# A change to a kernel

A Trainium2 kernel in raw Bass for eight cores. Each change is traced through the code before it is run; then its result is given, and at the end why.

## The inputs

From the reference program:

~~~python
kernel_name = 'mk_prb_d1_jaxref_1024_5ca4b2'
~~~

The reference program's inputs, by name, type and shape, before any split over the cores:

~~~text
L0_attn_x: float32 [4, 4096, 1024]
L0_attn_w_qkv: float32 [3072, 1024]
L0_attn_b_qkv: float32 [3072]
L0_attn_w_g1: float32 [64, 1024]
L0_attn_b_g1: float32 [64]
L0_attn_w_g2: float32 [1024, 64]
L0_attn_b_g2: float32 [1024]
L0_attn_w_out: float32 [1024, 1024]
L0_attn_b_out: float32 [1024]
L0_attn_ln_g: float32 [1024]
L0_attn_ln_b: float32 [1024]
L0_ffn_Wfc_s: float32 [1024, 4096]
L0_ffn_bfc_s: float32 [4096]
L0_ffn_Wproj_s: float32 [4096, 1024]
L0_ffn_bproj_s: float32 [1024]
L0_ffn_Wr: float32 [1024, 8]
L0_ffn_Wfc: float32 [8, 1024, 4096]
L0_ffn_bfc: float32 [8, 4096]
L0_ffn_Wproj: float32 [8, 4096, 1024]
L0_ffn_bproj: float32 [8, 1024]
~~~

## The kernel

This version passes the check below. Parts that the changes do not touch are left out, as marked.

~~~python
import numpy as np
import ml_dtypes
import concourse.bass as bass
import concourse.mybir as mybir
from concourse.bass_utils import run_bass_kernel_spmd
F32 = mybir.dt.float32
BF16 = mybir.dt.bfloat16
I32 = mybir.dt.int32
U32 = mybir.dt.uint32
AF = mybir.ActivationFunctionType
ALU = mybir.AluOpType
AX = mybir.AxisListType
B, SEQ, H = 4, 4096, 1024
T = 2048
NT = 16
NE = 8
EPS = 1e-5
CAP = 576
COL = CAP // 2
MAXPASS = 32
CF_BFC = 82
S_BANKS = (6, 7, 0, 1, 2, 3, 4, 5)
QUAD = 32
PJ_A = (4, 5, 6, 7, 0)
PJ_B = (1, 2, 3, 4, 5)
def build_nc():
    nc = bass.Bass("TRN2", target_bir_lowering=False)
    def din(name, shape, dtype=F32):
        return nc.dram_tensor(name, shape, dtype, kind="ExternalInput").ap()
# ... lines 30 to 44 left out
    d_xn = nc.dram_tensor("xn_dram", [T, H], BF16, kind="Internal").ap()
    d_list = nc.dram_tensor("list_dram", [128 * 128, 1], I32, kind="Internal").ap()
    d_tab = nc.dram_tensor("pass_dram", [MAXPASS, 2], I32, kind="Internal").ap()
    d_list2 = nc.dram_tensor("extra_list_dram", [MAXPASS, 128], I32, kind="Internal").ap()
    d_xo = nc.dram_tensor("extra_xn_dram", [MAXPASS, 128, H], BF16, kind="Internal").ap()
    d_y = nc.dram_tensor("y_dram", [NE * CAP + 1, H], F32, kind="Internal").ap()
    d_yo = nc.dram_tensor("y_extra_dram", [MAXPASS * 128 + 1, H], F32, kind="Internal").ap()
    d_out = nc.dram_tensor("out", [T, H], F32, kind="ExternalOutput").ap()
    BASE = 16512
    def A(name, shape, dtype, off):
        return nc.alloc_sbuf_tensor_at(name, shape, dtype, offset=BASE + off).ap()
    acc = [A(f"acc{i}", [128, H], F32, 4096 * i) for i in range(NT)]
    xs = [A(f"xs{i}", [128, H], F32, 4096 * i) for i in range(8)]
    ekT = [A(f"ekT{i}", [128, 8 * 512], BF16, 32768 + 8192 * i) for i in range(2)]
    vb = [A(f"vb{i}", [128, 4 * H], BF16, 49152 + 8192 * i) for i in range(2)]
    xnT = A("xnT", [128, 8 * T], BF16, 65536)
    RING = 98304
# ... lines 62 to 69 left out
    HB = 131072
# ... lines 71 to 74 left out
    RT = HB + 16384
    oneA = A("oneA", [128, 32 * 128], BF16, 0)
    oneB = A("oneB", [128, 32 * 256], BF16, 8192)
    lg_m1 = A("lg_m1", [128, 16], F32, RT)
    lg_m2 = A("lg_m2", [128, 16], F32, RT + 64)
    lg_d = A("lg_d", [128, 16], F32, RT + 128)
    lg_e = A("lg_e", [128, 16], F32, RT + 192)
    lg_den = A("lg_den", [128, 16], F32, RT + 256)
    lg_r = A("lg_r", [128, 32], F32, RT + 320)
    lg_eq = A("lg_eq", [128, 128], F32, RT + 512)
    lg_sc = A("lg_sc", [128, 128], F32, RT + 1024)
    oh1 = A("oh1", [128, 128], F32, RT + 1536)
    oh2 = A("oh2", [128, 128], F32, RT + 2048)
    lg2 = A("lg2", [128, 128], F32, RT + 2560)
    omask = A("omask", [128, 128], BF16, RT + 3072)
    tot = [A(f"tot{i}", [128, 24 * 8], F32, RT + 3584 + 768 * i) for i in range(2)]
    pos = A("pos", [128, 128], F32, RT + 5120)
    possel = A("possel", [128, 128], F32, RT + 5632)
    posk = A("posk", [128, 32], F32, RT + 6144)
    expk = A("expk", [128, 32], F32, RT + 6272)
    slf = [A(f"slf{i}", [128, 32], F32, RT + 6400 + 128 * i) for i in range(4)]
    inside = A("inside", [128, 32], F32, RT + 6912)
    sli = [A(f"sli{i}", [128, 32], I32, RT + 7040 + 128 * i) for i in range(3)]
    tb_n = A("tb_n", [128, 8], F32, RT + 7424)
    tb_g = A("tb_g", [128, 8], F32, RT + 7456)
    tb_i = A("tb_i", [128, 8], I32, RT + 7488)
    tb_f = A("tb_f", [128, 8], F32, RT + 7520)
    tb_ov = A("tb_ov", [128, 8], F32, RT + 7552)
    tb_c = [A(f"tb_c{i}", [128, 16], F32, RT + 7616 + 64 * i) for i in range(2)]
    tb_e = A("tb_e", [128, MAXPASS], F32, RT + 7744)
    tb_s = A("tb_s", [128, MAXPASS], F32, RT + 7872)
    tb_col = A("tb_col", [128, MAXPASS], F32, RT + 8000)
    tb_le = A("tb_le", [128, MAXPASS * 8], F32, RT + 8256)
    tb_lp = A("tb_lp", [128, MAXPASS * 8], F32, RT + 9280)
    s_sb = A("s_sb", [128, 512], F32, 163840)
    bvc = A("bvc", [128, 512], F32, 165888)
    xh = [A(f"xh{i}", [128, H], BF16, 163840 + 2048 * i) for i in range(2)]
    xnoT = [A(f"xnoT{i}", [128, 8 * 512], BF16, 167936 + 8192 * i) for i in range(2)]
    th = [A(f"th{i}", [128, 8 * 256], F32, 167936 + 8192 * i) for i in range(2)]
    ub = [A(f"ub{i}", [128, 128], F32, 184320 + 512 * i) for i in range(8)]
    brow_a = A("brow_a", [128, H], F32, 163840)
    brow_b = A("brow_b", [128, H], F32, 185344)
    ektm = [A(f"ektm{i}", [128, H], BF16, 184320 + 2048 * i) for i in range(4)]
    xnb = [A(f"xnb{i}", [128, H], BF16, 192512 + 2048 * i) for i in range(4)]
    xgT = A("xgT", [128, 8 * CAP], BF16, 167936)
    yst = [A(f"yst{i}", [128, 512], F32, 177152 + 2048 * i) for i in range(4)]
    bprow = A("bprow", [128, H], F32, 185344)
    xgs = [A(f"xgs{i}", [128, H], BF16, 190464 + 2048 * i) for i in range(5)]
    yg = [A(f"yg{i}", [128, H], F32, 167936 + 4096 * i) for i in range(4)]
    cursor = [200704]
    def C(name, shape, dtype, size):
        off = cursor[0]
        cursor[0] += (size + 31) // 32 * 32
        return A(name, shape, dtype, off)
    cf = C("packed_f32_sb", [128, CF_BFC + (NE + 1) * 32], F32, (CF_BFC + (NE + 1) * 32) * 4)
    bq_sb, bk_sb, bg2_sb, lng, lnb, revi = [cf[:, 8 * i:8 * i + 8] for i in range(6)]
    lane = cf[:, 48:49]
    bg1_sb = cf[0:64, 49:50]
    pit = cf[:, 50:50 + MAXPASS]
    bfc = cf[:, CF_BFC:CF_BFC + (NE + 1) * 32]
    ch = C("packed_bf16_sb", [128, 3 * 128], BF16, 768)
    ident, upper, iota = [ch[:, 128 * i:128 * i + 128] for i in range(3)]
    ones16 = C("ones16", [128, 128], BF16, 256)
    wr_sb = C("wr_sb", [128, 64], BF16, 128)
    wg1_sb = C("wg1_sb", [128, 512], BF16, 1024)
    wg2_sb = C("wg2_sb", [64, H], BF16, 2048)
    lgt = C("lgt", [128, 128], F32, 512)
    idx = C("idx", [128, 128], I32, 512)
    slots = C("slots", [128, 32], I32, 128)
    lcol = C("lcol", [128, 32], F32, 128)
    lrow = C("lrow", [128, 32], F32, 128)
    zrow = C("zrow", [8, 128], F32, 512)
    gsel = C("gsel", [128, 32], F32, 128)
    kmax = C("kmax", [128, 9 * 8], F32, 288)
    kbm = C("kbm", [128, 64], F32, 256)
    knb = C("knb", [128, 64], F32, 256)
    kz = C("kz", [128, 64], F32, 256)
    kdm = C("kdm", [128, 64], F32, 256)
    ksc = C("ksc", [128, 64], F32, 256)
    zsum = [C(f"zsum{i}", [128, 8], F32, 32) for i in range(2)]
    ztmp = C("ztmp", [128, 8], F32, 32)
    zinv = C("zinv", [128, 8], F32, 32)
    xst = [C(f"xst{i}", [128, 12], F32, 64) for i in range(4)]
    xmv = [C(f"xmv{i}", [128, 8], F32, 32) for i in range(2)]
# ... lines 159 to 175 left out
    otab = C("otab", [1, 2], I32, 32)
    oidx = C("oidx", [128, MAXPASS], I32, 4 * MAXPASS)
    obfc = C("obfc", [128, 32], F32, 128)
    assert cursor[0] <= 212864, cursor[0]
    psum = nc.alloc_psum_tensor("ps", [128, 8 * 512], F32).ap()
    def bank(b, n=512):
        return psum[:, b * 512:b * 512 + n]
    def bank16(b):
        return psum[:, b * 512:(b + 1) * 512].bitcast(BF16)
    def v3(ap, w):
        return ap.rearrange("p (c w) -> p c w", w=w)
    sem = nc.alloc_semaphore
    s_first = sem("first_constants_in")
    s_const = sem("constants_in")
    s_bv = sem("v_bias_in")
    s_half = sem("affine_rows_halved")
    s_set = sem("constants_set")
    s_x = [sem(f"x_tile{i}_in") for i in range(8)]
    s_xst = [sem(f"xn_tile{i}_stored") for i in range(4)]
    s_wr = sem("router_weights_in")
    s_wk = [sem(f"wk{i}_in") for i in range(4)]
    s_wv = [sem(f"wv{i}_in") for i in range(2)]
    s_wg = sem("gate_weights_in")
    s_wq = sem("wq_in")
    s_wo = sem("wo_in")
    s_vec = sem("vector_steps")
    s_act = sem("scalar_steps")
    s_pool = sem("gpsimd_steps")
    s_stat = sem("x_stats")
    s_rstd = sem("x_rstd")
    s_nmr = sem("x_shift")
    s_xn = sem("x_normalised")
    s_xtr = sem("xn_turned")
    s_xev = sem("xn_turned_copied")
    s_lg = sem("logits_made")
    s_lgc = sem("logits_copied")
    s_kmm = sem("k_tiles")
    s_vmm = sem("v_tiles")
    s_nb = sem("k_maxima")
    s_exp = sem("k_exponentials")
    s_vcp = sem("v_copied")
    s_ektr = sem("ek_turned")
    s_ekev = sem("ek_turned_copied")
    s_smm = sem("kv_products")
    s_sup = sem("kv_sums")
    s_dm = sem("k_max_steps")
    s_sc = sem("kv_rescales")
    s_kv = sem("kv_ready")
    s_rd = sem("router_difference")
    s_re = sem("router_exponential")
    s_mask = sem("expert_mask")
    s_pos = sem("positions_made")
    s_posc = sem("positions_taken")
    s_slot = sem("slots_ready")
    s_yz = sem("zero_row_stored")
    s_one = sem("list_selectors_made")
    s_lst = sem("lists_summed")
    s_idx = sem("lists_ready")
    s_ls = sem("lists_stored")
    s_tab = sem("pass_table")
    s_br = sem("bias_rows_in")
    s_brow = sem("bias_row_summed")
    s_badd = sem("bias_row_added")
    s_kz = sem("kv_cleared")
    s_xr = [sem(f"x_again{g}") for g in range(4)]
    s_qmm = sem("q_tiles")
    s_qact = sem("q_activated")
    s_ghm = sem("gate_hidden_made")
    s_ghc = sem("gate_hidden_copied")
    s_ao = sem("attn_tiles")
    s_y0 = sem("attn_rsqrt_guess")
    s_rs = sem("attn_rsqrt")
    s_xh = sem("attn_normalised")
    s_gmm = sem("gate_tiles")
    s_gact = sem("gate_activated")
    s_xt = sem("attn_turned")
    s_u = sem("attn_affine")
    s_gt = sem("attn_gated")
    s_om = sem("out_halves")
    s_oev = sem("out_added")
    s_xg = [sem(f"tokens{j}_in") for j in range(5)]
    s_xgtr = sem("tokens_turned")
    s_xgev = sem("tokens_turned_copied")
    s_ring = [sem(f"ring{r}_in") for r in range(4)]
# ... lines 260 to 296 left out
        def __init__(self, eng, s):
            self.eng, self.s, self.n = eng, s, 0
        def step(self, ins):
            ins.then_inc(self.s, 1)
            self.n += 1
        def settle(self):
            if self.n:
                self.eng.wait_ge(self.s, self.n)
# ... lines 305 to 311 left out
                eng.wait_ge(s_spj, 32 * c + 16 * (k - 1))
        elif k < 8:
            eng.wait_ge(s_fc, 32 * e + 4 * (k + 1))
        elif k % 4 < 3:
            eng.wait_ge(s_pjs, 6 * e + 3 * ((k - 8) // 4) + k % 4 + 1)
        else:
            eng.wait_ge(s_pj, 8 * e + 4 * ((k - 8) // 4) + 4)
    def block_source(u):
        if u < 128:
            e, k = u // 16 + 1, u % 16
            return d_wfc[e, k] if k < 8 else d_wpj[e, k - 8]
        c, k = (u - 128) // 4, (u - 128) % 4
        return d_wfc[0, 2 * c + k] if k < 2 else d_wpj[0, 4 * (k - 2) + c]
    def turn_steps(g):
        return (4, 5, 6, 7) if g == 1 else (0, 2, 4, 6) if g < 7 else ()
    def v_part(g, o):
        return (o % 4, o // 4) if g == 0 else (o // 2, o % 2)
    def k_bank(g, j):
        return 2 + j % 4 if g == 0 else 2 + j % 2
    def out_bank(i, half):
        return 7 if half == 0 else 6 if i < 10 else 5
    def nmr_count(g, t):
        return 4 * g + t + 1 if g < 2 else g + 7
    def rows(ap, r0, n):
        return ap[r0:r0 + n, :]
    def xn_target(i):
        if i < NT:
            return v3(xnT[:], T)[:, :, i * 128:(i + 1) * 128]
        return v3(xnoT[(i // 4) % 2][:], 512)[:, :, (i % 4) * 128:(i % 4) * 128 + 128]
    def xn_block(g, hc, t, n):
        if g < 4:
            c0 = hc * T + g * 512 + t * 128
            return xnT[:, c0:c0 + n]
        c0 = hc * 512 + t * 128
        return xnoT[g % 2][:, c0:c0 + n]
    def sync_program(eng):
        def load_x(i):
            eng.dma_start(xs[i % 8][:], rows(d_x, i * 128, 128)).then_inc(s_x[i % 8], 16)
        def store_xn(i):
            eng.wait_ge(s_xn, i + 1)
            eng.dma_start(rows(d_xn, i * 128, 128), xnb[i % 4][:]).then_inc(s_xst[i % 4], 16)
        for i in range(4):
            load_x(i)
        eng.dma_start(cf[:], d_cf).then_inc(s_const, 16)
        for i in range(4):
            store_xn(i)
        eng.wait_ge(s_wk[3], 16)
        for i in range(4, 8):
            load_x(i)
        for h in range(2):
            eng.dma_start(bvc[64 * h:64 * h + 64, :],
                          d_bv[h:h + 1, :].broadcast_to([64, 512])).then_inc(s_bv, 16)
        eng.wait_ge(s_wv[0], 16)
        for i in range(8, 12):
            load_x(i)
        for i in range(4, 24):
            if i < NT:
                store_xn(i)
            else:
                eng.wait_ge(s_xn, i + 1)
            load_x(i + 8)
        eng.wait_ge(s_xn, 32)
        eng.wait_ge(s_lst, 1)
        for i in range(8):
            eng.dma_start(acc[i][:], rows(d_x, i * 128, 128)).then_inc(s_xr[i // 4], 16)
        eng.wait_ge(s_smm, 64)
        for i in range(8, NT):
            eng.dma_start(acc[i][:], rows(d_x, i * 128, 128)).then_inc(s_xr[i // 4], 16)
        eng.wait_ge(s_idx, 1)
        eng.dma_start(d_list.rearrange("(p c) o -> p (c o)", c=128), idx[:]).then_inc(s_ls, 16)
        for e in range(NE):
            if e:
                eng.wait_ge(s_yev, 10 * e)
            else:
                eng.wait_ge(s_oev, 32)
            eng.dma_start(bprow[:], d_bpj[e + 1:e + 2, :].broadcast_to([128, H])
                          ).then_inc(s_bp, 16)
            for k in range(10 * e, 10 * e + 10):
                half, j = (k % 10) // 5, k % 5
                eng.wait_ge(s_yev, k + 1)
                n = 64 if j == 4 else 128
                r0 = e * CAP + j * 128
                eng.dma_start(
                    d_y[r0:r0 + n, half * 512:half * 512 + 512],
                    yst[k % 4][0:n, :]).then_inc(s_yst[k % 4], 16)
        eng.wait_ge(s_tab, 1)
        n_pass = eng.value_load(npass[0:1, 0:1])
        with eng.If(n_pass > 0):
            for b in range(4):
                eng.wait_ge(s_yst[b], 320)
            eng.wait_ge(s_pj, 64)
            eng.wait_ge(s_ls, 16)
            eng.dma_start(d_tab.rearrange("(a i) k -> a (i k)", a=1), tab[:]).then_inc(o_tab, 16)
            eng.wait_ge(o_tab, 16)
            eng.sem_inc(o_tab, -16)
            eng.wait_ge(o_zero, 1)
            eng.dma_start(d_list2, yst[0][0:MAXPASS, 0:128].bitcast(I32)).then_inc(o_yz, 16)
            eng.dma_start(d_yo[0:1, 0:512], yst[0][0:1, :]).then_inc(o_yz, 16)
            eng.dma_start(d_yo[0:1, 512:1024], yst[0][0:1, :]).then_inc(o_yz, 16)
            for n in range(2 * MAXPASS):
                eng.dma_start(
                    d_yo[1 + n // 2 * 128:129 + n // 2 * 128, n % 2 * 512:n % 2 * 512 + 512],
                    yst[0][:]).then_inc(o_yz, 16)
# ... lines 415 to 472 left out
    def gpsimd_program(eng):
# ... lines 474 to 482 left out
        def load_wk(i):
            eng.dma_start(wk_sb[:, i * 2048:(i + 1) * 2048],
                          d_wk[:, i * 2048:(i + 1) * 2048]).then_inc(s_wk[i], 16)
        def load_wv(i):
            eng.dma_start(wv_sb[:, i * 4096:(i + 1) * 4096],
                          d_wv[:, i * 4096:(i + 1) * 4096]).then_inc(s_wv[i], 16)
# ... lines 489 to 508 left out
        def fetch(u):
            if u >= 4:
                wait_block_used(eng, u - 4)
            eng.dma_start(ring[u % 4][:], block_source(u)).then_inc(s_ring[u % 4], 16)
        def gather(e, j):
            if e:
                eng.wait_ge(s_xgtr, 5 * e)
            eng.indirect_dma_start(
                out=xgs[j][:], out_offset=None, in_=d_xn,
                in_offset=bass.IndirectOffsetOnAxis(
                    idx[:, e * 16 + j:e * 16 + j + 1].bitcast(U32), 0)
            ).then_inc(s_xg[j], 16)
# ... lines 521 to 523 left out
        eng.wait_ge(s_xtr, 32)
        eng.wait_ge(s_smm, 64)
        for i in range(NT):
            r = i % 2
# ... lines 528 to 576 left out
        def gather_y(n):
            if n >= 4:
                eng.wait_ge(s_comb, n - 3)
            i, k = n // 2, n % 2
            eng.indirect_dma_start(
                out=yg[n % 4][:], out_offset=None, in_=d_y,
                in_offset=bass.IndirectOffsetOnAxis(
                    slots[:, 16 * k + i:16 * k + i + 1].bitcast(U32), 0)
            ).then_inc(s_yg[n % 4], 16)
# ... lines 586 to 603 left out
    def tensor_program(eng):
        logged = [0]
        turned = [0]
        def turn_x(i):
# ... lines 608 to 615 left out
            for hc in range(8):
                ins = eng.transpose(bank16(b)[:, hc * 128:(hc + 1) * 128],
                                    xnb[i % 4][:, hc * 128:(hc + 1) * 128], ident[:])
            ins.then_inc(s_xtr, 1)
            turned[0] = i + 1
        def logits(g, t):
            eng.wait_ge(s_xev, turned[0])
            if logged[0] == 0:
                eng.wait_ge(s_wr, 16)
            else:
                eng.wait_ge(s_lgc, logged[0])
            for hc in range(8):
                ins = eng.matmul(bank(0)[:, 0:8], xn_block(g, hc, t, 128),
                                 wr_sb[:, hc * 8:(hc + 1) * 8],
                                 start=(hc == 0), stop=(hc == 7))
            ins.then_inc(s_lg, 1)
            logged[0] += 1
        def k_tile(g, j):
            n = 8 * g + j
            if j == 0:
                eng.wait_ge(s_xev, 4 * (g + 1))
            if g == 0:
                eng.wait_ge(s_wk[j // 2], 16)
            if g:
                eng.wait_ge(s_exp, n - 1)
            elif j >= 4:
                eng.wait_ge(s_exp, j - 3)
            for hc in range(8):
                ins = eng.matmul(bank(k_bank(g, j)), wk_sb[:, j * H + hc * 128:j * H + hc * 128 + 128],
                                 xn_block(g, hc, 0, 512), start=(hc == 0), stop=(hc == 7))
            ins.then_inc(s_kmm, 1)
        def v_tile(g, o):
            n = 8 * g + o
            t, half = v_part(g, o)
            if g == 0 and o % 4 == 0:
                eng.wait_ge(s_wv[o // 4], 16)
            if n >= 2:
                eng.wait_ge(s_vcp, n - 1)
            else:
                eng.wait_ge(s_exp, 7 + o)
            for hc in range(8):
                ins = eng.matmul(bank(4 + o % 2), xn_block(g, hc, t, 128),
                                 wv_sb[:, half * 4096 + hc * 512:half * 4096 + hc * 512 + 512],
                                 start=(hc == 0), stop=(hc == 7))
            ins.then_inc(s_vmm, 1)
        def turn_ek(g, t):
            if g or t:
                eng.wait_ge(s_ekev, 4 * g + t)
            eng.wait_ge(s_exp, 8 * (g + 1))
            for c in range(8):
                ins = eng.transpose(
                    bank16(1)[:, c * 128:(c + 1) * 128],
                    ekT[g % 2][:, c * 512 + t * 128:c * 512 + t * 128 + 128], ident[:])
            ins.then_inc(s_ektr, 1)
        def kv_pair(g, c):
            if c == 0:
                eng.wait_ge(s_ekev, 4 * (g + 1))
                eng.wait_ge(s_vcp, 8 * (g + 1))
            if c % 4 == 0 and g:
                eng.wait_ge(s_sup, 2 * (g - 1) + c // 4 + 1)
            b, o = 6 + c // 4, (c % 4) * 128
            for t in range(4):
                ins = eng.matmul(bank(b)[:, o:o + 128], ektm[t][:, c * 128:(c + 1) * 128],
                                 vb[g % 2][:, t * H + c * 128:t * H + c * 128 + 128],
                                 start=(t == 0), stop=(t == 3))
            ins.then_inc(s_smm, 1)
        eng.wait_ge(s_first, 16)
        eng.wait_ge(s_set, 8)
        for t in range(4):
            turn_x(t)
        for j in range(8):
            k_tile(0, j)
            if j % 2:
                logits(0, j // 2)
        for o in range(8):
            v_tile(0, o)
            if o >= 5:
                turn_x(o - 1)
        turn_x(7)
        for g in range(1, 8):
            for j in range(8):
                if j in turn_steps(g):
                    turn_x(4 * (g + 1) + turn_steps(g).index(j))
                if g < 4 and j % 2:
                    logits(g, j // 2)
                if g == 5 and j == 1:
                    eng.wait_ge(s_mask, 1)
                    eng.wait_ge(s_xev, 25)
                    eng.matmul(bank(0)[:, 0:128], upper[:], omask[:], start=True, stop=True)
                    eng.matmul(bank(0)[:, 128:256], ones16[:], omask[:],
                               start=True, stop=True).then_inc(s_pos, 1)
                k_tile(g, j)
                if j < 4:
                    turn_ek(g - 1, j)
                else:
                    kv_pair(g - 1, 2 * (j - 4))
                    kv_pair(g - 1, 2 * (j - 4) + 1)
                v_tile(g, j)
                if g == 7:
                    if j == 0:
                        eng.wait_ge(s_xev, 32)
                    eng.wait_ge(s_one, 4 * (j + 1))
                    for n in range(4 * j, 4 * j + 4):
                        ins = eng.matmul(bank(0)[:, 0:256], oneA[:, n * 128:(n + 1) * 128],
                                         oneB[:, n * 256:(n + 1) * 256],
                                         start=(n == 0), stop=(n == 31))
        ins.then_inc(s_lst, 1)
        def q_tile(g, d, b):
            for hc in range(8):
                ins = eng.matmul(bank(b), wq_sb[:, d * H + hc * 128:d * H + hc * 128 + 128],
                                 xnT[:, hc * T + g * 512:hc * T + g * 512 + 512],
                                 start=(hc == 0), stop=(hc == 7))
            ins.then_inc(s_qmm, 1)
        def gate_tiles(u):
            m, c = u // 4, u % 4
            if u == 0:
                eng.wait_ge(s_sup, 15)
            elif u == 1:
                eng.wait_ge(s_sup, 16)
            elif u % 2 == 0 and 8 <= u < 28:
                eng.wait_ge(s_oev, u - 6)
            elif u % 2 and u >= 7:
                eng.wait_ge(s_oev, u - 6)
            else:
                eng.wait_ge(s_gact, 2 * (u - 1))
            eng.wait_ge(s_ghc, m // 2 + 1)
            for k in range(2):
                d = 2 * c + k
                ins = eng.matmul(bank(6 + u % 2)[:, k * 256:(k + 1) * 256],
                                 wg2_sb[:, d * 128:(d + 1) * 128],
                                 ghT[:, m * 256:(m + 1) * 256], start=True, stop=True)
            ins.then_inc(s_gmm, 1)
        eng.wait_ge(s_wq, 16)
        for j in range(8):
            if j < 2:
                eng.wait_ge(s_exp, 63 + j)
            else:
                eng.wait_ge(s_qact, j - 1)
            q_tile(0, j, 2 + j % 2)
            if j < 4:
                turn_ek(7, j)
            else:
                kv_pair(7, 2 * (j - 4))
                kv_pair(7, 2 * (j - 4) + 1)
        eng.wait_ge(s_wg, 32)
        for g in range(4):
            if g < 2:
                eng.wait_ge(s_vcp, 63 + g)
            else:
                eng.wait_ge(s_ghc, g - 1)
            for hc in range(8):
                ins = eng.matmul(bank(4 + g % 2)[0:64, :], wg1_sb[:, hc * 64:(hc + 1) * 64],
                                 xnT[:, hc * T + g * 512:hc * T + g * 512 + 512],
                                 start=(hc == 0), stop=(hc == 7))
            ins.then_inc(s_ghm, 1)
        for u in range(2):
            gate_tiles(u)
        def attn_tile(i):
            g, t = i // 4, i % 4
            eng.wait_ge(s_qact, 8 * (g + 1))
            if i == 0:
                eng.wait_ge(s_kv, 2)
                eng.wait_ge(s_idx, 1)
                eng.wait_ge(s_ekev, 32)
            elif i >= 2:
                eng.wait_ge(s_xh, i - 1)
            for c in range(8):
                o = 1024 * (i % 2) + c * 128
                ins = eng.matmul(psum[:, o:o + 128],
                                 qT[g % 2][:, c * 512 + t * 128:c * 512 + t * 128 + 128],
                                 kvbd[:, c * 128:(c + 1) * 128], start=True, stop=True)
            ins.then_inc(s_ao, 1)
        def turn_attn(i):
            eng.wait_ge(s_xh, i + 1)
            if i:
                eng.wait_ge(s_u, 8 * i)
            else:
                eng.wait_ge(s_ghc, 3)
            for c in range(8):
                ins = eng.transpose(bank16(4)[:, c * 128:(c + 1) * 128],
                                    xh[i % 2][:, c * 128:(c + 1) * 128], ident[:])
            ins.then_inc(s_xt, 1)
        def out_half(k, half):
            eng.wait_ge(s_gt, 8 * (k + 1))
            if k == 0 and half == 0:
                eng.wait_ge(s_wo, 16)
            if k < 14 and half == 0:
                eng.wait_ge(s_gact, 4 * (k + 2) + 4)
            elif k < 10:
                eng.wait_ge(s_gact, 4 * (k + 2) + 6)
            elif k == 10:
                eng.wait_ge(s_qact, 32)
            else:
                eng.wait_ge(s_oev, 2 * k - 1 + half)
            for c in range(8):
                ins = eng.matmul(bank(out_bank(k, half)), gT[k % 3][:, c * 128:(c + 1) * 128],
                                 wo_sb[:, half * 4096 + c * 512:half * 4096 + c * 512 + 512],
                                 start=(c == 0), stop=(c == 7))
            ins.then_inc(s_om, 1)
        def q_next(i, n):
            g, d = i // 4 + 1, 2 * (i % 4) + n
            if g == 1 and d == 0:
                eng.wait_ge(s_ghc, 4)
            else:
                eng.wait_ge(s_qact, 8 * g + d)
            q_tile(g, d, 5)
# ... lines 822 to 845 left out
        def turn_tokens(e, j, b):
            eng.wait_ge(s_xg[j], 16 * (e + 1))
            for hc in range(8):
                ins = eng.transpose(bank16(b)[:, hc * 128:(hc + 1) * 128],
                                    xgs[j][:, hc * 128:(hc + 1) * 128], ident[:])
            ins.then_inc(s_xgtr, 1)
        eng.wait_ge(s_gact, 64)
# ... lines 853 to 865 left out
        def fc_part(e, m, part, n):
            u = 16 * e + m // 4
            c0 = part * COL
            for c in range(8):
                w = ring[u % 4][:, c * 512 + (m % 4) * 128:c * 512 + (m % 4) * 128 + 128]
                ins = eng.matmul(bank(2 * (m % 2) + part, n), w,
                                 xgT[:, c * CAP + c0:c * CAP + c0 + n],
                                 start=(c == 0), stop=(c == 7))
            return ins
# ... lines 875 to 889 left out
        def tail_block(e, half, mg, rows):
            u = 16 * e + 8 + 4 * half + mg
            b = (PJ_B if half else PJ_A)[4]
            n = 128 // rows
            for ml in range(8):
                m, p = 8 * mg + ml, rows * (ml % n)
                eng.matmul(bank(b)[p:p + rows, :], hid[:, m * CAP + 512:m * CAP + 512 + rows],
                           ring[u % 4][:, ml * 512:(ml + 1) * 512],
                           start=(m < n), stop=(m >= 32 - n))
# ... lines 899 to 958 left out
        with eng.If(n_pass > 0):
            eng.wait_ge(s_yev, 80)
            with eng.Fori(0, n_pass):
                eng.wait_ge(o_ld, 48)
                eng.sem_inc(o_ld, -48)
                for hc in range(8):
                    ins = eng.transpose(bank16(6)[:, hc * 128:(hc + 1) * 128],
                                        xgs[0][:, hc * 128:(hc + 1) * 128], ident[:])
                ins.then_inc(o_tr, 1)
                eng.wait_ge(o_xev, 1)
# ... lines 969 to 1038 left out
    def vector_program(eng):
        vs = Steps(eng, s_vec)
        def x_stats(g, t):
# ... lines 1042 to 1049 left out
            ins = eng.bn_aggr(xmv[g % 2][:, 2 * t:2 * t + 2], xst[t][:])
            if t == 3 or g < 2:
                ins.then_inc(s_stat, 1)
            else:
                vs.step(ins)
        def x_shift(g, t, n):
            eng.wait_ge(s_rstd, nmr_count(g, t))
            if g >= 2:
                eng.wait_ge(s_xn, 4 * (g - 1))
            eng.scalar_tensor_tensor(
                xnm[g % 2][:, t:t + n], v3(xmv[g % 2][:], 2)[:, t:t + n, 0], -1.0,
                xrs[g % 2][:, t:t + n], ALU.mult, ALU.mult).then_inc(s_nmr, 1)
        def x_copy(i):
            eng.wait_ge(s_xtr, i + 1)
            b = i % 2 if i < 8 else 0
            eng.tensor_copy(xn_target(i), v3(bank16(b), 128)).then_inc(s_xev, 1)
        def over_c(ap):
            return v3(ap, 1).broadcast_to([128, 8, 64])
        def kv_scale(g):
            eng.wait_ge(s_sc, g)
            eng.wait_ge(s_sup, 2 * g)
            vs.step(eng.tensor_tensor(v3(s_sb[:], 64), v3(s_sb[:], 64),
                                      over_c(ksc[:, 8 * g:8 * g + 8]), ALU.mult))
        def kv_update(g, part):
            eng.wait_ge(s_smm, 8 * g + 4 * part + 4)
            if part == 0:
                vs.settle()
            for h in range(2):
                p = slice(64 * h, 64 * h + 64)
                dst = v3(s_sb[p, 256 * part:256 * part + 256], 64)
                src = v3(psum[p, 3072 + 512 * part:3584 + 512 * part], 128)[:, :, 64 * h:64 * h + 64]
                if g == 0:
                    ins = eng.tensor_copy(dst, src)
# ... lines 1083 to 1087 left out
        def z_update(g):
            eng.wait_ge(s_exp, 8 * (g + 1))
            if g == 0:
                vs.step(eng.tensor_copy(zsum[0][:], kz[:, 0:8]))
            else:
                eng.wait_ge(s_sc, g)
                vs.settle()
                vs.step(eng.tensor_tensor(ztmp[:], zsum[(g - 1) % 2][:],
                                          ksc[:, 8 * g:8 * g + 8], ALU.mult))
                vs.settle()
                vs.step(eng.tensor_tensor(zsum[g % 2][:], ztmp[:],
                                          kz[:, 8 * g:8 * g + 8], ALU.add))
        def k_max(g, j):
            n = 8 * g + j
            eng.wait_ge(s_kmm, n + 1)
            vs.step(eng.reduce_max(kbm[:, n:n + 1], bank(k_bank(g, j)), axis=AX.X))
            vs.settle()
            vs.step(eng.scalar_tensor_tensor(
                kmax[:, n + 8:n + 9], kbm[:, n:n + 1], bk_sb[:, j:j + 1],
                kmax[:, n:n + 1], ALU.add, ALU.max))
            vs.settle()
            eng.tensor_tensor(knb[:, n:n + 1], bk_sb[:, j:j + 1], kmax[:, n + 8:n + 9],
                              ALU.subtract).then_inc(s_nb, 1)
        def te(ap):
            return v3(ap, 8)
        def over_e(ap):
            return v3(ap, 1).broadcast_to([128, 16, 8])
        def over_t(ap):
            return ap.unsqueeze(1).broadcast_to([128, 16, 8])
# ... lines 1117 to 1129 left out
        def route_first():
            eng.wait_ge(s_lgc, 16)
            pick_top(lgt, lg_m1, oh1, 0)
            vs.step(eng.scalar_tensor_tensor(lg2[:], oh1[:], -1e30, lgt[:], ALU.mult, ALU.add))
        def route_second():
            pick_top(lg2, lg_m2, oh2, 1)
            eng.tensor_tensor(lg_d[:], lg_m2[:], lg_m1[:], ALU.subtract).then_inc(s_rd, 1)
            eng.tensor_tensor(omask[:], oh1[:], oh2[:], ALU.add).then_inc(s_mask, 1)
        def route_gates():
            eng.wait_ge(s_re, 1)
            vs.step(eng.tensor_scalar(lg_den[:], lg_e[:], 1.0, None, ALU.add))
            vs.settle()
            vs.step(eng.reciprocal(gsel[:, 0:16], lg_den[:]))
            vs.settle()
            vs.step(eng.tensor_tensor(gsel[:, 16:32], lg_e[:], gsel[:, 0:16], ALU.mult))
# ... lines 1145 to 1180 left out
        def route_selector(n):
            i = n % 16
            vs.step(eng.tensor_scalar(oneA[:, n * 128:(n + 1) * 128], iota[:], lrow[:, n:n + 1],
                                      None, ALU.is_equal))
            vs.step(eng.tensor_scalar(oneB[:, n * 256:n * 256 + 128], iota[:], lcol[:, n:n + 1],
                                      lane[:, 0:1], ALU.is_equal, ALU.mult))
            eng.tensor_scalar(oneB[:, n * 256 + 128:n * 256 + 256], iota[:], lcol[:, n:n + 1],
                              float(i), ALU.is_equal, ALU.mult).then_inc(s_one, 1)
        def route_lists():
            eng.wait_ge(s_lst, 1)
            vs.step(eng.tensor_copy(lg_sc[:], bank(0)[:, 0:128]))
            vs.settle()
            eng.scalar_tensor_tensor(idx[:], bank(0)[:, 128:256], 128.0, lg_sc[:],
                                     ALU.mult, ALU.add).then_inc(s_idx, 1)
        def pass_table():
            def over_i(ap):
                return ap.unsqueeze(1).broadcast_to([128, MAXPASS, 8])
# ... lines 1198 to 1216 left out
            last = tb_c[1]
            le, lp = v3(tb_le[:], 8), v3(tb_lp[:], 8)
            vs.step(eng.tensor_tensor(le, over_i(last[:, 8:16]),
                                      v3(pit[:], 1).broadcast_to([128, MAXPASS, 8]), ALU.is_le))
            vs.step(eng.tensor_scalar(tb_ov[:], last[:, 7:15], 128.0, 1.0 - 512.0,
                                      ALU.mult, ALU.add))
# ... lines 1223 to 1243 left out
            vs.step(eng.tensor_tensor(sloto[:], slf[2][:], slf[3][:], ALU.mult))
            vs.step(eng.tensor_copy(v3(tab[:], 2)[:, :, 0], tb_e[0:1, :]))
            vs.step(eng.tensor_copy(v3(tab[:], 2)[:, :, 1], tb_col[0:1, :]))
            vs.settle()
            eng.tensor_copy(npass[:], last[0:1, 15:16]).then_inc(s_tab, 1)
# ... lines 1249 to 1330 left out
        eng.wait_ge(s_sup, 16)
        vs.step(eng.tensor_tensor(v3(s_sb[:], 64), v3(s_sb[:], 64), over_c(zinv[:]), ALU.mult))
        vs.settle()
        eng.wait_ge(s_kz, 1)
        eng.wait_ge(s_bv, 32)
        for h in range(2):
            p = slice(64 * h, 64 * h + 64)
            eng.tensor_tensor(v3(kvbd[p, :], 128)[:, :, 64 * h:64 * h + 64], v3(s_sb[p, :], 64),
                              v3(bvc[p, :], 64), ALU.add).then_inc(s_kv, 1)
        def gate_attn(i):
            for d in range(8):
                eng.wait_ge(s_u, 8 * i + d + 1)
                eng.wait_ge(s_gact, 8 * (i // 2) + d + 1)
                if i >= 3 and d == 0:
                    eng.wait_ge(s_om, 2 * (i - 2))
                o = d * 256 + 128 * (i % 2)
                eng.scalar_tensor_tensor(gT[i % 3][:, d * 128:(d + 1) * 128],
                                         th[(i // 2) % 2][:, o:o + 128], 1.0, ub[d][:],
                                         ALU.add, ALU.mult).then_inc(s_gt, 1)
        def out_add(i, half):
            eng.wait_ge(s_xr[i // 4], 64)
            eng.wait_ge(s_om, 2 * i + half + 1)
            dst = acc[i][:, half * 512:half * 512 + 512]
            eng.tensor_tensor(dst, dst, bank(out_bank(i, half)), ALU.add).then_inc(s_oev, 1)
# ... lines 1355 to 1406 left out
        with eng.If(n_pass > 0):
# ... lines 1408 to 1410 left out
            with eng.Fori(0, n_pass):
                eng.wait_ge(o_tr, 1)
                eng.sem_inc(o_tr, -1)
                eng.tensor_copy(v3(xgT[:], CAP)[:, :, 0:128],
                                v3(bank16(6), 128)).then_inc(o_xev, 1)
                for u in range(16):
                    if u >= 2:
# ... lines 1418 to 1425 left out
                    eng.sem_inc(o_cast, 1)
                    if u == 12 or u == 15:
                        half = u // 14
                        eng.wait_ge(o_pj, 1)
# ... lines 1430 to 1444 left out
        def combine(n):
            i, k = n // 2, n % 2
            eng.wait_ge(s_yg[n % 4], 16 * (n // 4 + 1))
            if n:
                eng.wait_ge(s_comb, n)
            eng.scalar_tensor_tensor(acc[i][:], yg[n % 4][:],
                                     gsel[:, 16 * k + i:16 * k + i + 1], acc[i][:],
                                     ALU.mult, ALU.add).then_inc(s_comb, 1)
# ... lines 1453 to 1460 left out
            if n >= 4:
                eng.wait_ge(s_comb, min(32, 2 * (n // 4)))
            if n >= 80:
                eng.wait_ge(s_badd, NT)
            eng.tensor_tensor(dst, dst, bank(S_BANKS[n % 8]), ALU.add).then_inc(s_sadd, 1)
            if c < 2 and n % 4 == 3:
                m = 2 * (8 * c + (n % 32) // 4)
                eng.wait_ge(s_sadd, n + 1)
                combine(m)
                combine(m + 1)
            if n == 63:
                eng.wait_ge(s_br, 32)
                eng.tensor_tensor(brow_a[:], brow_a[:], brow_b[:], ALU.add).then_inc(s_brow, 1)
                eng.wait_ge(s_brow, 1)
            if 64 <= n < 80:
                eng.wait_ge(s_sadd, n + 1)
                eng.tensor_tensor(acc[i][:], acc[i][:], brow_a[:], ALU.add).then_inc(s_badd, 1)
    def scalar_program(eng):
        eng.dma_start(ch[:], d_ch).then_inc(s_first, 16)
        eng.wait_ge(s_set, 1)
        eng.activation(warm[:], epsc[:], AF.Ln)
        def x_rstd(g, t, n):
            k = nmr_count(g, t)
            eng.wait_ge(s_stat, k)
            if g >= 2:
                eng.wait_ge(s_nmr, nmr_count(g - 2, 3))
            eng.activation(xlv[g % 2][:, t:t + n], v3(xmv[g % 2][:], 2)[:, t:t + n, 1], AF.Ln,
                           bias=epsc[:]).then_inc(s_act, 1)
            eng.wait_ge(s_act, k)
            eng.activation(xrs[g % 2][:, t:t + n], xlv[g % 2][:, t:t + n], AF.Exp,
                           scale=-0.5).then_inc(s_rstd, 1)
        def x_apply(i):
            g, t = i // 4, i % 4
            eng.wait_ge(s_nmr, nmr_count(g, t))
            if i >= 4:
                eng.wait_ge(s_xtr, i - 3)
                if i - 4 < NT:
                    eng.wait_ge(s_xst[i % 4], 16 * ((i - 4) // 4 + 1))
            eng.activation(xnb[i % 4][:], xs[i % 8][:], AF.Identity,
                           bias=xnm[g % 2][:, t:t + 1],
                           scale=xrs[g % 2][:, t:t + 1]).then_inc(s_xn, 1)
        def ek_copy(g, t):
            eng.wait_ge(s_ektr, 4 * g + t + 1)
            eng.copy(ektm[t][:], bank16(1)).then_inc(s_ekev, 1)
        def k_exp(g, j):
            n = 8 * g + j
            eng.wait_ge(s_nb, n + 1)
            eng.activation(ekT[g % 2][:, j * 512:(j + 1) * 512], bank(k_bank(g, j)), AF.Exp,
                           bias=knb[:, n:n + 1], accum_out=kz[:, n:n + 1]).then_inc(s_exp, 1)
        def v_copy(g, o):
            n = 8 * g + o
            t, half = v_part(g, o)
            eng.wait_ge(s_vmm, n + 1)
            eng.copy(vb[g % 2][:, t * H + half * 512:t * H + half * 512 + 512],
                     bank(4 + o % 2)).then_inc(s_vcp, 1)
        eng.wait_ge(s_set, 8)
        for t in range(4):
            x_rstd(0, t, 1)
            x_apply(t)
        for j in range(8):
            k_exp(0, j)
        for o in range(8):
            v_copy(0, o)
            if 3 <= o < 7:
                x_rstd(1, o - 3, 1)
                x_apply(o + 1)
        for g in range(1, 8):
            for j in range(8):
                if g == 1 and j in (2, 6):
                    x_rstd(2 + j // 4, 0, 4)
                if 1 < g < 6 and j == 5:
                    x_rstd(g + 2, 0, 4)
                if j < 4:
                    ek_copy(g - 1, j)
                k_exp(g, j)
                v_copy(g, j)
                if g == 1 and 2 <= j < 6:
                    x_apply(8 + j - 2)
                if g == 1 and j >= 6:
                    x_apply(12 + j - 6)
                if 1 < g < 7 and j in (1, 3):
                    x_apply(4 * (g + 1) + 2 + j // 2)
                if 1 < g < 6 and j in (5, 7):
                    x_apply(4 * (g + 2) + (j - 5) // 2)
                if g == 4 and j == 4:
                    eng.wait_ge(s_rd, 1)
                    eng.activation(lg_e[:], lg_d[:], AF.Exp).then_inc(s_re, 1)
            eng.wait_ge(s_dm, g)
            eng.activation(ksc[:, 8 * g:8 * g + 8], kdm[:, 8 * g:8 * g + 8],
                           AF.Exp).then_inc(s_sc, 1)
        def q_act(g, d, b):
            eng.wait_ge(s_qmm, 8 * g + d + 1)
            eng.activation(qT[g % 2][:, d * 512:(d + 1) * 512], bank(b), AF.Silu,
                           bias=bq_sb[:, d:d + 1]).then_inc(s_qact, 1)
        def gate_acts(u):
            m, c = u // 4, u % 4
            eng.wait_ge(s_gmm, u + 1)
            if m >= 2:
                eng.wait_ge(s_gt, 8 * (2 * m - 2))
            for k in range(2):
                d = 2 * c + k
                eng.activation(th[m % 2][:, d * 256:(d + 1) * 256],
                               bank(6 + u % 2)[:, k * 256:(k + 1) * 256], AF.Tanh,
                               bias=bg2_sb[:, d:d + 1], scale=0.5).then_inc(s_gact, 1)
        def attn_affine(i):
            eng.wait_ge(s_xt, i + 1)
            for d in range(8):
                if i:
                    eng.wait_ge(s_gt, 8 * (i - 1) + d + 1)
                eng.activation(ub[d][:], bank16(4)[:, d * 128:(d + 1) * 128], AF.Identity,
                               bias=lnb[:, d:d + 1], scale=lng[:, d:d + 1]).then_inc(s_u, 1)
        def attn_norm(i):
            r = i % 2
            eng.wait_ge(s_rs, i + 1)
            if i >= 2:
                eng.wait_ge(s_xt, i - 1)
            eng.activation(xh[r][:], psum[:, 1024 * r:1024 * r + 1024], AF.Identity,
                           bias=anr[r][:], scale=arz[r][:]).then_inc(s_xh, 1)
        eng.wait_ge(s_const, 16)
        eng.wait_ge(s_half, 3)
        for j in range(8):
            q_act(0, j, 2 + j % 2)
            if j < 4:
                ek_copy(7, j)
        for g in range(4):
            eng.wait_ge(s_ghm, g + 1)
            eng.activation(ghT[:, g * 512:(g + 1) * 512], bank(4 + g % 2)[0:64, :], AF.Identity,
                           bias=bg1_sb[:]).then_inc(s_ghc, 1)
        for u in range(2):
            gate_acts(u)
        eng.wait_ge(s_kv, 2)
        for i in range(NT):
            if i < 12:
                q_act(i // 4 + 1, 2 * (i % 4), 5)
            if i:
                attn_affine(i - 1)
            if i < 15:
                gate_acts(2 + 2 * i)
            if i < 12:
                q_act(i // 4 + 1, 2 * (i % 4) + 1, 5)
            attn_norm(i)
            if i < 15:
                gate_acts(3 + 2 * i)
        attn_affine(NT - 1)
        def tokens_copy(e, j, b):
            eng.wait_ge(s_xgtr, 5 * e + j + 1)
            n = 64 if j == 4 else 128
            eng.copy(v3(xgT[:], CAP)[:, :, j * 128:j * 128 + n],
                     v3(bank16(b), 128)[:, :, 0:n]).then_inc(s_xgev, 1)
        eng.wait_ge(s_gt, 8 * (NT - 1) + 1)
        for j in range(5):
            tokens_copy(0, j, (6, 0, 1, 2, 6)[j])
        for e in range(NE):
            for m in range(32):
                eng.wait_ge(s_fc, 32 * e + m + 1)
                p0 = 1024 * (m % 2)
                eng.activation(
                    v3(hid[:, m * CAP:(m + 1) * CAP], COL),
                    v3(psum[:, p0:p0 + 1024], 512)[:, :, 0:COL], AF.Gelu_apprx_tanh,
                    bias=bfc[:, 32 * (e + 1) + m:32 * (e + 1) + m + 1]).then_inc(s_gelu, 1)
            if e < NE - 1:
                for j in range(5):
                    tokens_copy(e + 1, j, 6 + j % 2)
        n_pass = eng.value_load(npass[0:1, 0:1])
        with eng.If(n_pass > 0):
# ... lines 1626 to 1643 left out
        def _(eng):
            sync_program(eng)
        @block.gpsimd
        def _(eng):
            gpsimd_program(eng)
        @block.tensor
        def _(eng):
            tensor_program(eng)
        @block.vector
        def _(eng):
            vector_program(eng)
        @block.scalar
        def _(eng):
            scalar_program(eng)
    return nc
def _rows128(w, k):
    return w.reshape(k, 128, -1).transpose(1, 0, 2)
def _bias_tile(b, n):
    return np.ascontiguousarray(b.reshape(n, 128).T)
def kernel(L0_attn_x, L0_attn_w_qkv, L0_attn_b_qkv, L0_attn_w_g1, L0_attn_b_g1,
# ... lines 1664 to 1668 left out
    def arr(a):
        return np.asarray(a, dtype=f32)
    def flat(a):
        return np.ascontiguousarray(a.reshape(128, -1))
# ... lines 1673 to 1675 left out
    def by_dtile(w):
        return flat(_rows128(w.T, 8).reshape(128, 8, 8, 128).transpose(0, 2, 1, 3))
    def by_half(w):
        return flat(_rows128(w.T, 8).reshape(128, 8, 2, 512).transpose(0, 2, 1, 3))
# ... lines 1680 to 1691 left out
    def row(b):
        return np.ascontiguousarray(arr(b)[None, :])
    bg1 = np.zeros((128, 1), f32)
    bg1[:64, 0] = arr(L0_attn_b_g1)
    packed_f32 = np.ascontiguousarray(np.concatenate([
# ... lines 1697 to 1699 left out
        np.tile(np.arange(8, 0, -1, dtype=f32)[None], (128, 1)),
        np.arange(128, dtype=f32)[:, None], bg1,
        np.tile(np.arange(MAXPASS, dtype=f32)[None], (128, 1)), bfc_t], axis=1))
    packed_bf16 = np.ascontiguousarray(np.concatenate([
        np.eye(128, dtype=f32), np.triu(np.ones((128, 128), f32), 1),
        np.tile(np.arange(128, dtype=f32)[None], (128, 1))], axis=1)).astype(ml_dtypes.bfloat16)
# ... lines 1706 to 1731 left out
~~~

## The check

Each version is built for the chip and then run in the instruction-level simulator with its race detector on. The run must end, and the outputs must be finite and agree with the reference within bounds. A version can fail by a data race, a semaphore race, a deadlock, NaN or inf, wrong values, a read of memory that it has not written, or a refusal by the build. The simulator fills memory that was never written with NaN and refuses most reads of bytes that still belong to an earlier tile. The race detector takes semaphore waits and drains, with what follows from them, as order. Queue order serves between TensorE's matmuls and transposes, except in the row-tile case below; on another engine it does not order a compute instruction's write after an earlier compute instruction's read, whatever the distance. It also counts as data races, when nothing orders them, two engines on one PSUM bank and 32-partition quadrant, reads included; two matmuls from different row tiles of one tiling mode into one bank and quadrant; and two Pool instructions in which different Q7 cores both read or both write the same 16 partitions, the cores being counted from each operand's start partition. A wait on an engine's compute instruction covers its earlier compute instructions. Most reads of SBUF or PSUM bytes last written under another tensor's name are refused, padding included.

## Change 1, to the kernel above

~~~diff
--- before.py
+++ after.py
@@ -114,6 +114,7 @@
     ub = [A(f"ub{i}", [128, 128], F32, 184320 + 512 * i) for i in range(8)]
     brow_a = A("brow_a", [128, H], F32, 163840)
     brow_b = A("brow_b", [128, H], F32, 185344)
+    ekbig = A("ekbig", [128, 4 * H], BF16, 184320)
     ektm = [A(f"ektm{i}", [128, H], BF16, 184320 + 2048 * i) for i in range(4)]
     xnb = [A(f"xnb{i}", [128, H], BF16, 192512 + 2048 * i) for i in range(4)]
     xgT = A("xgT", [128, 8 * CAP], BF16, 167936)
@@ -214,8 +215,7 @@
     s_nb = sem("k_maxima")
     s_exp = sem("k_exponentials")
     s_vcp = sem("v_copied")
-    s_ektr = sem("ek_turned")
-    s_ekev = sem("ek_turned_copied")
+    s_ekt = sem("ek_turned")
     s_smm = sem("kv_products")
     s_sup = sem("kv_sums")
     s_dm = sem("k_max_steps")
@@ -350,6 +350,14 @@
         def store_xn(i):
             eng.wait_ge(s_xn, i + 1)
             eng.dma_start(rows(d_xn, i * 128, 128), xnb[i % 4][:]).then_inc(s_xst[i % 4], 16)
+        def turn_ek(g):
+            eng.wait_ge(s_exp, 8 * (g + 1))
+            if g:
+                eng.wait_ge(s_smm, 8 * g)
+            for j in range(8):
+                eng.dma_start_transpose(
+                    v3(ekbig[:], H)[:, :, j * 128:(j + 1) * 128],
+                    ekT[g % 2][:, j * 512:j * 512 + 512]).then_inc(s_ekt, 16)
         for i in range(4):
             load_x(i)
         eng.dma_start(cf[:], d_cf).then_inc(s_const, 16)
@@ -370,6 +378,10 @@
             else:
                 eng.wait_ge(s_xn, i + 1)
             load_x(i + 8)
+            if i % 4 == 3:
+                turn_ek((i - 7) // 4)
+        for g in range(5, 8):
+            turn_ek(g)
         eng.wait_ge(s_xn, 32)
         eng.wait_ge(s_lst, 1)
         for i in range(8):
@@ -658,18 +670,9 @@
                                  wv_sb[:, half * 4096 + hc * 512:half * 4096 + hc * 512 + 512],
                                  start=(hc == 0), stop=(hc == 7))
             ins.then_inc(s_vmm, 1)
-        def turn_ek(g, t):
-            if g or t:
-                eng.wait_ge(s_ekev, 4 * g + t)
-            eng.wait_ge(s_exp, 8 * (g + 1))
-            for c in range(8):
-                ins = eng.transpose(
-                    bank16(1)[:, c * 128:(c + 1) * 128],
-                    ekT[g % 2][:, c * 512 + t * 128:c * 512 + t * 128 + 128], ident[:])
-            ins.then_inc(s_ektr, 1)
         def kv_pair(g, c):
             if c == 0:
-                eng.wait_ge(s_ekev, 4 * (g + 1))
+                eng.wait_ge(s_ekt, 128 * (g + 1))
                 eng.wait_ge(s_vcp, 8 * (g + 1))
             if c % 4 == 0 and g:
                 eng.wait_ge(s_sup, 2 * (g - 1) + c // 4 + 1)
@@ -705,9 +708,7 @@
                     eng.matmul(bank(0)[:, 128:256], ones16[:], omask[:],
                                start=True, stop=True).then_inc(s_pos, 1)
                 k_tile(g, j)
-                if j < 4:
-                    turn_ek(g - 1, j)
-                else:
+                if j >= 4:
                     kv_pair(g - 1, 2 * (j - 4))
                     kv_pair(g - 1, 2 * (j - 4) + 1)
                 v_tile(g, j)
@@ -752,9 +753,7 @@
             else:
                 eng.wait_ge(s_qact, j - 1)
             q_tile(0, j, 2 + j % 2)
-            if j < 4:
-                turn_ek(7, j)
-            else:
+            if j >= 4:
                 kv_pair(7, 2 * (j - 4))
                 kv_pair(7, 2 * (j - 4) + 1)
         eng.wait_ge(s_wg, 32)
@@ -776,7 +775,6 @@
             if i == 0:
                 eng.wait_ge(s_kv, 2)
                 eng.wait_ge(s_idx, 1)
-                eng.wait_ge(s_ekev, 32)
             elif i >= 2:
                 eng.wait_ge(s_xh, i - 1)
             for c in range(8):
@@ -1499,9 +1497,6 @@
             eng.activation(xnb[i % 4][:], xs[i % 8][:], AF.Identity,
                            bias=xnm[g % 2][:, t:t + 1],
                            scale=xrs[g % 2][:, t:t + 1]).then_inc(s_xn, 1)
-        def ek_copy(g, t):
-            eng.wait_ge(s_ektr, 4 * g + t + 1)
-            eng.copy(ektm[t][:], bank16(1)).then_inc(s_ekev, 1)
         def k_exp(g, j):
             n = 8 * g + j
             eng.wait_ge(s_nb, n + 1)
@@ -1530,8 +1525,6 @@
                     x_rstd(2 + j // 4, 0, 4)
                 if 1 < g < 6 and j == 5:
                     x_rstd(g + 2, 0, 4)
-                if j < 4:
-                    ek_copy(g - 1, j)
                 k_exp(g, j)
                 v_copy(g, j)
                 if g == 1 and 2 <= j < 6:
@@ -1580,8 +1573,6 @@
         eng.wait_ge(s_half, 3)
         for j in range(8):
             q_act(0, j, 2 + j % 2)
-            if j < 4:
-                ek_copy(7, j)
         for g in range(4):
             eng.wait_ge(s_ghm, g + 1)
             eng.activation(ghT[:, g * 512:(g + 1) * 512], bank(4 + g % 2)[0:64, :], AF.Identity,
~~~

### Trace

1. Hunks in order.
 - `ekbig` is allocated as [128, 4096] BF16 at offset 184320. That covers 184320 to 192512, the bytes of `ektm[0..3]` and of the later `ub` tiles.
 - `s_ektr` and `s_ekev` are replaced by `s_ekt`.
 - Sync gains `turn_ek(g)`: eight transposing DMAs per group from `ekT[g % 2]` into `ekbig`, +16 each. It is called for g = 0..4 inside the x loop and for 5..7 after it.
 - Tensor loses its `turn_ek` (transposes into bank 1). `kv_pair` waits `s_ekt >= 128 * (g + 1)`. `attn_tile` loses `s_ekev >= 32`.
 - Scalar loses `ek_copy`, which copied bank 1 into `ektm[t]`.

2. Layout. Before, `ektm[t][tok, c*128+p]` held `ekT[p, c*512+t*128+tok]`. Now DMA j reads 512 columns from `j*512` and writes the view `[128, 4, 128]` with block stride 1024 and column start `j*128`. Read as token block t going to middle index t, element (tok, t, p) lands at column `t*1024 + j*128 + p`. That byte is `184320 + 2048*t + 2*(j*128+p)`, the address of `ektm[t]` column `j*128+p`. The two address maps coincide.

3. Legality. The element is BF16 (2 bytes), there are 128 partitions, the target is SBUF, and sub-block starts are multiples of 256 bytes. The issuer is SP. The Trainium skill's page "DMA: Bandwidth & Descriptors" allows plain transposes on the hardware queues under these limits, and also warns of corruption when two streams transpose at once. In the printed lines only SP transposes; the gathers printed are plain. The partition comes from dim 0 of both operands as written. Whether the builder takes a 3-D output for a [128, 512] input is not shown, and no refusal follows from a printed line.

4. Does sync stall? The loop runs i = 4..23 with calls at i = 7, 11, 15, 19, 23, giving `(i-7)//4` = 0, 1, 2, 3, 4.
 - g=0: waits `s_exp >= 8`, after `store_xn(7)`. `x_apply(7)` comes after v_copy(0,6), itself after the eight `k_exp(0, j)`. Nothing in group 1 is needed.
 - g=1: waits `s_exp >= 16` and `s_smm >= 8`. The latter comes from `kv_pair(0, 7)` at tensor g=1, j=7, which needs `s_ekt >= 128` from the earlier call. Held behind it are store 12 and load 20. `x_apply(16)` at scalar g=2, j=5 is the first to need store 12 (`s_xst[0] >= 64`), after group 1.
 - g=3: `s_exp >= 32`, `s_smm >= 24`; load 28 follows, and group 7's `x_rstd` is at scalar g=5, j=5.
 - g=4: i=23 needs `s_xn >= 24`, met by `x_apply(23)` at scalar g=4, j=3; then `s_exp >= 40` at the end of group 4. Tensor first wants `s_ekt >= 640` at g=5, j=4.
 - g=7: `s_exp >= 64`, `s_smm >= 56` from tensor g=7, j=7. `kv_pair(7, 0)` then waits 1024 = 8*128.
 The placement of vector's `x_stats` calls is left out, but scalar's uses leave room. No cycle appears.

5. Could the shared `s_ekt` be met early? Group g's DMAs are issued only after `s_smm >= 8 * g`, which follows tensor's wait for `128 * g`. So at most eight are in flight, and 128*(g+1) is reached only when all have landed in full. The count is exact.

6. Overwrites of buffers the DMAs touch. `ekbig` is rewritten after `s_smm >= 8 * g`, meaning all eight `kv_pair(g-1, c)` are complete. `ekT[g % 2]` is next written by `k_exp(g+2, 0)`, which waits `s_nb`, behind vector's `s_kmm` wait, behind `k_tile(g+2, 0)`. Tensor issues that after `kv_pair(g, 0)` waited for the DMAs. Closed on both sides.

7. Removed waits. `s_ekev >= 32` in `attn_tile` guarded bank 1 against the copy out of it; neither transposes nor copies use bank 1 for this any longer. Earlier users of bank 1 are `x_copy` for odd i < 8. The tensor stream waits `s_xev >= 8` at `k_tile(1, 0)`. `ub` is written after `s_xt`, hence after attention tiles that waited `s_kv >= 2`, which vector reaches past `s_sup >= 16` and the last products. `acc` loads over `ekT` still wait `s_smm >= 64`.

8. Who writes the bytes that `kv_pair` reads, and under which name? The operand is unchanged: `ektm[t][:, c * 128:(c + 1) * 128]`. The only producer of `ektm[t]` was `eng.copy(ektm[t][:], bank16(1))`, now deleted, and both its calls are gone. The new producer writes `v3(ekbig[:], H)[:, :, j * 128:(j + 1) * 128]`. `ekbig` and `ektm0` to `ektm3` are separate `alloc_sbuf_tensor_at` tensors with different names, not slices of one.

9. First meeting: tensor g=1, j=4 runs `kv_pair(0, 0)`. It passes `s_ekt >= 128` and `s_vcp >= 8`, then its t=0 matmul reads `ektm0` bytes 184320 to 184576 of each partition. Those bytes were last written by DMA j=0 under `ekbig`. The check refuses this read of bytes last written under another tensor's name, although the addresses and the data agree. No line writes under `ektm0` before this, and the semaphore does not alter ownership. The fault is met on every schedule.

10. Ranking. Ordering, counts and layout hold in steps 2 to 7; the unsettled point is the builder's acceptance of the transpose output view, which no printed line decides. The certain fault is the ownership of the stationary operand. The version should build, run group 0, and be stopped at the first KV product by a read of another tensor's bytes.

Verdict before the run: it reads memory that it has not written, or goes out of bounds (chance of passing: 6 in 100).

### Result

The version read memory that it had not written, or went out of bounds.

~~~text
RuntimeError: Attempt to read data for sbuf tensor ektm0_149 (id: 112) accessed memory that's potentially conflicting with
  - ekbig_148 (line 55, 
~~~

## Why change 1 failed

Another version passed the same check. Against the failing version:

~~~diff
--- before.py
+++ after.py
@@ -115,7 +115,7 @@
     brow_a = A("brow_a", [128, H], F32, 163840)
     brow_b = A("brow_b", [128, H], F32, 185344)
     ekbig = A("ekbig", [128, 4 * H], BF16, 184320)
-    ektm = [A(f"ektm{i}", [128, H], BF16, 184320 + 2048 * i) for i in range(4)]
+    ektm = [ekbig[:, H * i:H * (i + 1)] for i in range(4)]
     xnb = [A(f"xnb{i}", [128, H], BF16, 192512 + 2048 * i) for i in range(4)]
     xgT = A("xgT", [128, 8 * CAP], BF16, 167936)
     yst = [A(f"yst{i}", [128, 512], F32, 177152 + 2048 * i) for i in range(4)]
~~~

The diff deletes `eng.copy(ektm[t][:], bank16(1))`, the only writer of the four `ektm` tensors, and has SP's transposing DMAs write `v3(ekbig[:], H)[:, :, j * 128:(j + 1) * 128]` instead. `kv_pair` still reads `ektm[t][:, c * 128:(c + 1) * 128]`. `ekbig` and `ektm0` are separate `alloc_sbuf_tensor_at` tensors, both at offset 184320. The tensor queue passes `s_ekt >= 128` and reads `ektm0`, whose bytes were last written as `ekbig`. The message names exactly that pair; the reading instruction is likely the t = 0 matmul of `kv_pair(0, 0)`.

The deciding rule is the check's own: most reads of bytes last written under another tensor's name are refused. The message applies it.

The repair's `ektm = [ekbig[:, H * i:H * (i + 1)] for i in range(4)]` makes the reader a slice of the written tensor. Slice i starts at 184320 + 2048 * i, the old address, so data, order and layout are unchanged. It removes the second name, which was the whole fault.

On a chip the matmul would fetch the same bytes after the same wait, by the code's addresses, so only the checker objects; not run there.

The trace in hindsight. The forecast was right. Steps 8 and 9 decided it: a deleted producer, a new one under another name, and the first read after `s_ekt >= 128`. Step 4 rested partly on the left-out `x_stats` placement, and step 3's view that only SP transposes rested on printed lines alone. The passing version, which keeps the same DMAs and waits, settles three doubts for the simulator and build: the 3-D transpose output is accepted, the sync queue does not deadlock, and the layout of step 2 gives values within bounds.

To carry over. When a change replaces the writer of an SBUF buffer by a write to a new tensor allocated at the same offset, check that the readers are slices of that new tensor; for most reads, equal addresses and a correct semaphore wait do not satisfy this checker.
